# A change to a kernel

A Trainium2 kernel in raw Bass. Each change is traced through the code before it is run; then its result is given, and at the end why.

## The inputs

The reference program's inputs, by name, type and shape:

~~~text
x: float32 [8, 256, 128]
ctx_1024: float32 [8, 64, 128]
mask_1x1xSxS2_fk1: float32 [1, 1, 256, 64]
mask_BxSxS2_bk1: bool [8, 256, 64]
L0_xattn_wq: float32 [128, 128]
L0_xattn_bq: float32 [128]
L0_xattn_wk: float32 [128, 128]
L0_xattn_bk: float32 [128]
L0_xattn_wv: float32 [128, 128]
L0_xattn_bv: float32 [128]
L0_xattn_wo: float32 [128, 128]
L0_xattn_bo: float32 [128]
L0_ffn_n1_w: float32 [128]
L0_ffn_n2_w: float32 [128]
L0_ffn_wq: float32 [128, 128]
L0_ffn_wk: float32 [128, 128]
L0_ffn_wv: float32 [128, 128]
L0_ffn_wo: float32 [128, 128]
L0_ffn_qn_w: float32 [8]
L0_ffn_kn_w: float32 [8]
L0_ffn_gate_w: float32 [4, 128]
L0_ffn_e0_up: float32 [256, 128]
L0_ffn_e0_down: float32 [128, 256]
L0_ffn_e1_w1: float32 [256, 128]
L0_ffn_e1_w2: float32 [256, 128]
L0_ffn_e1_down: float32 [128, 256]
L0_ffn_e2_l1: float32 [256, 128]
L0_ffn_e2_l2: float32 [256, 256]
L0_ffn_e2_l3: float32 [256, 256]
L0_ffn_e2_l4: float32 [128, 256]
L0_ffn_e3_down: float32 [128, 128]
L0_ffn_e3_up: float32 [256, 128]
L0_ffn_e3_out: float32 [128, 256]
L1_xattn_wq: float32 [16, 128, 64]
L1_xattn_bq: float32 [16, 64]
L1_xattn_wk: float32 [16, 128, 64]
L1_xattn_bk: float32 [16, 64]
L1_xattn_wv: float32 [16, 128, 64]
L1_xattn_bv: float32 [16, 64]
L1_xattn_wo: float32 [1024, 128]
L1_xattn_bo: float32 [128]
L1_ffn_gate_w: float32 [128, 8]
L1_ffn_w1: float32 [8, 128, 512]
L1_ffn_w3: float32 [8, 128, 512]
L1_ffn_w2: float32 [8, 512, 128]
L2_xattn_Wq: float32 [128, 128]
L2_xattn_bq: float32 [128]
L2_xattn_Wk: float32 [128, 128]
L2_xattn_bk: float32 [128]
L2_xattn_Wv: float32 [128, 128]
L2_xattn_bv: float32 [128]
L2_xattn_Wo: float32 [128, 128]
L2_xattn_bo: float32 [128]
L2_ffn_Wg: float32 [8, 128]
L2_ffn_W1: float32 [8, 256, 128]
L2_ffn_W2: float32 [8, 256, 128]
L2_ffn_W3: float32 [8, 128, 256]
L3_xattn_w_cq: float32 [128]
L3_xattn_b_cq: float32 []
L3_xattn_w_c: float32 [128]
L3_xattn_b_c: float32 []
L3_xattn_w_q: float32 [128]
L3_xattn_b_q: float32 []
L3_xattn_W_l: float32 [128, 512]
L3_xattn_b_l: float32 [128]
L3_ffn_gate_w: float32 [64, 128]
L3_ffn_gate_bias: float32 [64]
L3_ffn_eg_w: float32 [64, 64, 128]
L3_ffn_eu_w: float32 [64, 64, 128]
L3_ffn_ed_w: float32 [64, 128, 64]
L3_ffn_sg_w: float32 [128, 128]
L3_ffn_su_w: float32 [128, 128]
L3_ffn_sd_w: float32 [128, 128]
~~~

## The kernel

This version passes the check below. Parts that the changes do not touch are left out, as marked.

~~~python
from contextlib import ExitStack
import concourse.bass as bass
from concourse import mybir
F32 = mybir.dt.float32
F32R = mybir.dt.float32r
BF16 = mybir.dt.bfloat16
U8 = mybir.dt.uint8
ALU = mybir.AluOpType
ACT = mybir.ActivationFunctionType
X = mybir.AxisListType.X
P = 128
B, S, D = 8, 256, 128
KEYS = 64
TILES = B * S // P
TPB = S // P
HEADS = 16
HD = D // HEADS
GROUP = 4
GROUPS = TILES // GROUP
# ... lines 20 to 22 left out
def wait(eng, sem, value):
    if not isinstance(value, int) or value > 0:
        eng.wait_ge(sem, value)
def ds(i, n):
    return bass.ds(i * n, n)
class Memory:
    def __init__(self, nc, stack, tag=""):
        self.nc, self.stack, self.tag = nc, stack, tag
    def sb(self, name, shape, dt=F32):
        return self.stack.enter_context(self.nc.sbuf_tensor(self.tag + name, shape, dt))
    def ps(self, name, cols=512):
        return self.stack.enter_context(self.nc.psum_tensor(self.tag + name, [P, cols], F32))
    def sem(self, name):
        handle = self.stack.enter_context(self.nc.semaphore(self.tag + name))
        if self.tag:
            SPENT.append(handle.num)
        return handle
SPENT = []
def clear_spent(nc):
# ... lines 42 to 47 left out
                while n < len(nums) and nums[n] == nums[0] + n:
                    n += 1
                pool.sem_clear(range(nums[0], nums[0] + n))
                nums = nums[n:]
# ... lines 52 to 58 stand in the diff
        stats = m.sb("stats", [P, TILES, 6])
        sum2, dif, ssq, mean, dif2, var, std, rstd, std2, rstd2 = (m.sb(n, [P, TILES]) for n in (
            "sum2", "dif", "ssq", "mean", "dif2", "var", "std", "rstd", "std2", "rstd2"))
        scratch = m.sb("scratch", [P, 1])
        zn = [m.sb(f"zn{i}", [P, GROUP, D]) for i in range(2)]
        ps_t = [m.ps(f"ps_t{i}") for i in range(2)]
        E = gate_w.shape[1] if gate_w is not None else 0
        ps_g = m.ps("ps_g", max(512, TILES * E)) if gate_w is not None else None
        var_ready, std_ready, rstd2_ready = m.sem("var_ready"), m.sem("std_ready"), m.sem("rstd2_ready")
        normed, turned = m.sem("normed"), m.sem("turned")
        evacuated, logits_done, high_ready = m.sem("evacuated"), m.sem("logits_done"), m.sem("high_ready")
# ... lines 70 to 73 left out
        def _(dve):
            def low_part(g):
                cols = slice(g * 512, (g + 1) * 512)
                dve.wait_ge(high_ready, g + 1)
                nc.vector.tensor_tensor(parts[1][:, cols], out_T[:, cols], parts[0][:, cols], ALU.subtract)
# ... lines 79 to 101 left out
            for g in range(GROUPS):
# ... lines 103 to 121 left out
                if parts is not None and g > 0:
                    low_part(g - 1)
            if parts is not None:
                low_part(GROUPS - 1)
            if gate_w is not None:
                dve.wait_ge(logits_done, 1)
# ... lines 128 to 133 stand in the diff
                act.wait_ge(var_ready, half + 1)
                last = nc.scalar.activation(std[:, h], var[:, h], ACT.Sqrt, scale=root[0], bias=root[1])
                if out_natural is not None:
                    last = nc.scalar.activation(std2[:, h], var[:, h], ACT.Sqrt, scale=second[0], bias=second[1])
                last.then_inc(std_ready, 1)
            for g in range(GROUPS):
# ... lines 140 to 142 left out
                if parts is not None:
                    act.wait_ge(evacuated, g + 1)
                    nc.scalar.activation(parts[0][:, g * 512:(g + 1) * 512], out_T[:, g * 512:(g + 1) * 512], ACT.Copy)\
                        .then_inc(high_ready, 1)
# ... lines 147 to 150 left out
        def _(pe):
# ... lines 152 to 168 left out
            if gate_w is not None:
                router(GROUPS - 1).then_inc(logits_done, 1)
# ... lines 171 to 181 left out
def rotate(eng, step, lags=LAGS):
# ... lines 183 to 191 left out
def project_small(nc, tag, w, zT, ctx2T, ident, qT_all, kT_all, v2_all):
    with ExitStack() as stack:
# ... lines 194 to 197 left out
        q_done, q_out, k_done, v_done = m.sem("q_done"), m.sem("q_out"), m.sem("k_done"), m.sem("v_done")
# ... lines 199 to 226 left out
def attend_small(nc, tag, x, w, qT_all, kT_all, v2_all, ident, headmask, scale, neg=None, loads=None):
    with ExitStack() as stack:
# ... lines 229 to 240 left out
        ps_t = m.ps("ps_t", 1024)
# ... lines 242 to 307 left out
        def _(act):
            act.wait_ge(zeroed, 1)
            def step(t, r, b):
                p = r % 2
                if live(t, 0) and p == 0:
                    wait(act, o_done, t - 2)
                    for half in range(2):
                        rows = slice(64 * half, 64 * half + 64)
                        out = vaug[r // 2][rows, :].rearrange("p (j c) -> p j c", c=NA + 16)
                        src = v2_all[rows, bass.ds(b, 1), :].rearrange("p a (j e d) -> p (a j) e d", e=2, d=HD)
# ... lines 318 to 404 left out
def attend_wide(nc, tag, x, w, zT, kT_all, vT_all, ident, neg, ident_b, loads=None):
    scale = 0.125
    with ExitStack() as stack:
# ... lines 408 to 418 left out
        ps_t = m.ps("ps_t", 1024)
# ... lines 420 to 559 left out
def project_self(nc, tag, w, zT, ident, q_all, k_all, v_all, eps_tile):
    HALF = TILES // 2
    with ExitStack() as stack:
# ... lines 563 to 568 left out
        ps_t = {n: [m.ps(f"ps_{n}{i}") for i in range(2)] for n in "qk"}
        (p_done, sq_ready, ms_ready, root_ready, inverse_ready, n_ready, t_done, high_ready, low_ready) = (
            m.sem(n) for n in ("p_done", "sq_ready", "ms_ready", "root_ready", "inverse_ready", "n_ready", "t_done",
                               "high_ready", "low_ready"))
# ... lines 573 to 602 left out
        def _(act):
# ... lines 604 to 613 left out
            def high(t):
                act.wait_ge(t_done, t + 1)
                for n in "qk":
                    last = nc.scalar.activation(out_of[n][:, t, :, :].rearrange("p g c -> p (g c)"),
                                                ps_t[n][t % 2][0:ROWS, :], ACT.Copy, scale=w[n + "n"][:, 0:1])
                last.then_inc(high_ready, 1)
# ... lines 620 to 643 left out
        def _(dve):
# ... lines 645 to 652 left out
            def low(t):
                dve.wait_ge(high_ready, t + 1)
                for n in "qk":
                    r = low_rows[n]
                    part = out_of[n][r, t, :, :].rearrange("p g c -> p (g c)")
# ... lines 658 to 669 left out
def attend_self(nc, tag, x2, w, q_all, k_all, v_all, ident, groupmask, causal, ident_b):
    scale = float(HD) ** -0.5
    NA = D + HEADS
    CH = 12
    with ExitStack() as stack:
# ... lines 675 to 686 left out
        ps_t = [m.ps(f"ps_t{i}") for i in range(2)]
# ... lines 688 to 703 left out
        def alive(n, lag):
            return not isinstance(n, int) or 0 <= n - lag < B * CH
# ... lines 706 to 735 left out
        def _(pool):
            def fill(b):
# ... lines 738 to 746 left out
                for kb in range(2):
                    out = vaug[kb][:, :].rearrange("p (h c) -> p h c", c=NA + HD)[:, :, 0:HD]
                    src = v_all[:, bass.ds(b * 2 + kb, 1), :].rearrange("p a (h d) -> p (a h) d", d=HD)
# ... lines 750 to 807 left out
        def _(act):
            def step(n, r, b):
# ... lines 810 to 814 left out
                if alive(n, 0):
                    act.wait_ge(sub_done, n + 1)
                    nc.scalar.activation(sm[r % 3][:, :], sm[r % 3][:, :], ACT.Exp, scale=scale).then_inc(p_ready, 1)
                if found := finishing(TURN, r, b):
# ... lines 819 to 821 left out
                    nc.scalar.activation(onT[:, :], ps_w[:, 0:P], ACT.Copy).then_inc(onT_ready, 1)
            rotate_chunks(act, step, 8)
        @block.vector
        def _(dve):
# ... lines 826 to 832 left out
            def step(n, r, b):
                if alive(n, 0):
                    heads = 4 if r < 4 else 2
                    dve.wait_ge(s_done, n + 1)
                    wait(dve, t_done, n - 2)
# ... lines 838 to 840 left out
                    nc.vector.tensor_tensor(sm[r % 3][:, :].rearrange("p (h k) -> p h k", h=heads), s3,
                                            mx[r % 2][:, 0:heads].unsqueeze(2).broadcast_to([P, heads, 512 // heads]),
                                            ALU.subtract).then_inc(sub_done, 1)
                if found := finishing(NORMALISE, r, b):
                    par, tile = found
                    dve.wait_ge(pv_done, (b if r == 7 else b - 1) * CH + (4 if par == 0 else CH))
# ... lines 847 to 853 left out
                if found := finishing(ADD, r, b):
# ... lines 855 to 857 left out
                    nc.vector.tensor_tensor(row, row, ps_w[:, P + KEEP:2 * P], ALU.add).then_inc(x_done, 1)
            rotate_chunks(dve, step, 8)
def attend_two_way(nc, tag, x, w, zT, ctxT, ctx_nat, ident, ones, many):
    with ExitStack() as stack:
# ... lines 862 to 884 left out
        (wq_ready, qrow_done, set_up, slots_ready, s_done, sub_done, exp_done, a_ready, a_turned, aT_ready,
         row_sub, row_exp, row_ready, c_done, c2q_ready, ready, o_done, x_done, bias_added) = (m.sem(n) for n in (
# ... lines 887 to 890 left out
        block.sync(many.loads)
        @block.gpsimd
        def _(pool):
            def bias(i):
                for t in range(2 * TPB):
                    row = x[:, bass.ds(i * 2 * TPB + t, 1), :].rearrange("p a b -> p (a b)")
# ... lines 897 to 909 stand in the diff
            nc.tensor.matmul(ps_q[:, :], wq_bc[:, :], ctxT[:, :], start=True, stop=True).then_inc(qrow_done, 1)
            pe.wait_ge(set_up, 1)
            with pe.Fori(0, B // 2) as i:
                for r in two:
# ... lines 914 to 931 left out
                for r in two:
                    pe.wait_ge(ready, i * 2 + r + 1)
                    for j in range(TPB):
                        cols = slice(j * P, (j + 1) * P)
                        out = ps_s[r][:, S + j * P:S + (j + 1) * P]
                        nc.tensor.matmul(out, zs[r][:, cols], w14[r][:, :], start=True, stop=False)
                        nc.tensor.matmul(out, c2q[r][:, cols], w["wl"][:, 1, :], start=False, stop=False)
                        last = nc.tensor.matmul(out, prod[r][:, cols], w["wl"][:, 2, :], start=False, stop=True)
# ... lines 940 to 946 stand in the diff
                    nc.scalar.activation(flat, flat, ACT.Exp).then_inc(exp_done, 1)
                for r in two:
                    act.wait_ge(a_turned, i * 2 + r + 1)
                    nc.scalar.activation(aT[r][:, :], ps_a[r][0:KEYS, 0:S], ACT.Copy).then_inc(aT_ready, 1)
                    act.wait_ge(row_sub, i * 2 + r + 1)
                    nc.scalar.activation(row[r][:, :], row[r][:, :], ACT.Exp).then_inc(row_exp, 1)
# ... lines 953 to 958 stand in the diff
            nc.vector.tensor_tensor(const[:, :], w["b_q"][:, 0:1], w["b_c"][:, 0:1], ALU.add).then_inc(wq_ready, 1)
            nc.vector.tensor_scalar(R[:, 0:B * KEYS], ctxT[:, :], w["w_cq"][:, 0:1], w["w_c"][:, 0:1],
                                    ALU.mult, ALU.add)
            nc.vector.memset(R[:, B * KEYS:], 0.0)
            dve.drain()
            nc.vector.tensor_tensor(const[:, :], const[:, :], w["b_cq"][:, 0:1], ALU.add)
            dve.drain()
            dve.wait_ge(qrow_done, 1)
            nc.vector.tensor_scalar(qrow[:, :], ps_q[:, :], const[:, 0:1], None, ALU.add).then_inc(set_up, 1)
            dve.drain()
            with dve.Fori(0, B // 2) as i:
# ... lines 970 to 1004 left out
                for r in two:
# ... lines 1006 to 1012 left out
                    nc.vector.tensor_tensor(prod[r][:, :], zs[r][:, :], c2q[r][:, :], ALU.mult).then_inc(ready, 1)
# ... lines 1014 to 1019 left out
def top2_gates(nc, m, dve, act_sem, dve_sem, L, e, G, E, rank, eps):
# ... lines 1021 to 1038 left out
    nc.vector.tensor_tensor(e[:, :, :], L[:, :, :], wide(mx), ALU.subtract).then_inc(dve_sem, 1)
# ... lines 1040 to 1055 left out
    nc.vector.scalar_tensor_tensor(out=s2[:, :], in0=s1[:, :], scalar=eps, in1=s2[:, :], op0=ALU.mult, op1=ALU.add)
    dve.drain()
    nc.vector.reciprocal(s2[:, :], s2[:, :])
    dve.drain()
# ... lines 1060 to 1145 stand in the diff
                        if u >= 2:
                            pe.wait_ge(h_ready, p * U + u - 1)
                        rhs = [part[:, g * 512:(g + 1) * 512] for part in z]
                        for bank, name in ((ps_a[u % 2], "w1"), (ps_b[u % 2], "w3")):
                            lhs = [part[name][e][:, f * P:(f + 1) * P] for part in (weights.high, weights.low)]
                            three_passes(nc, bank[:, :], lhs, rhs).then_inc(up_done, 1)
                        if k > 0:
                            down(k - 1, f)
                for f in range(NF):
                    down(K - 1, f)
        @block.scalar
        def _(act):
            act.wait_ge(logits_shifted, 1)
# ... lines 1159 to 1169 stand in the diff
            with dve.Fori(0, E // 2) as p:
                def add(k):
                    dve.wait_ge(down_done, p * K + k + 1)
                    for j in range(GROUP):
                        t = (k % GROUPS) * GROUP + j
                        last = nc.vector.scalar_tensor_tensor(
                            out=x[:, t, :], in0=ps_y[k % 2][:, j * D:(j + 1) * D],
# ... lines 1177 to 1192 stand in the diff
    HID = ("a0", "a1", "u0", "u1", "b0", "b1", "g0", "v0", "g1", "v1", "c0", "c1", "d0", "p0", "p1")
    ORDER = HID[:13] + ("y0", "p0", "p1", "y1", "y2", "y3")
    ACT_OPS = ("a0", "a1", "u0", "u1", "b0", "b1", "g0", "g1", "c0", "c1", "d0", "p0", "p1")
    NB = 5
# ... lines 1197 to 1200 left out
    with ExitStack() as stack:
        m = Memory(nc, stack, tag)
        h = {n: m.sb("h_" + n, [P, 512]) for n in ACT_OPS + ("m0", "m1")}
        G = m.sb("G", [P, TILES, 4])
        gate_exp = m.sb("gate_exp", [P, TILES, 4])
        ps_h = [m.ps(f"ps_h{i}") for i in range(NB)]
        ps_y = [m.ps(f"ps_y{i}") for i in range(2)]
        logits_shifted, gates_exp = m.sem("logits_shifted"), m.sem("gates_exp")
        block_done, act_done, gated_done, down_done, added = (m.sem(n) for n in (
# ... lines 1210 to 1212 left out
        def wait_for(eng, names, g):
            gated = [int(n[1]) + 1 for n in names if n[0] == "m"]
            acts = [ACT_OPS.index(n) + 1 for n in names if n[0] != "m"]
            if gated:
                eng.wait_ge(gated_done, g * 2 + max(gated))
            if acts:
                eng.wait_ge(act_done, g * len(ACT_OPS) + max(acts))
        @block.tensor
        def _(pe):
            with pe.Fori(0, GROUPS) as g:
                for name in ORDER:
                    if name in DOWN:
                        inputs, wn, e = DOWN[name]
                        pe.wait_ge(added, g * 4 + max(0, e - 1))
# ... lines 1227 to 1231 left out
                        last.then_inc(down_done, 1)
# ... lines 1233 to 1240 left out
                    cols = slice(int(name[1]) * P, int(name[1]) * P + P)
# ... lines 1242 to 1250 left out
        def _(act):
            act.wait_ge(logits_shifted, 1)
            e_flat = gate_exp[:, :, :].rearrange("p a b -> p (a b)")
            nc.scalar.activation(e_flat, e_flat, ACT.Exp).then_inc(gates_exp, 1)
            with act.Fori(0, GROUPS) as g:
                for name in ACT_OPS:
                    act.wait_ge(block_done, g * len(HID) + HID.index(name) + 1)
                    gate = name[0] == "g"
                    nc.scalar.activation(h[name][:, :], bank[name][:, :], ACT.Tanh if gate else ACT.Gelu,
                                         scale=0.5 if gate else 1.0).then_inc(act_done, 1)
        @block.vector
        def _(dve):
            top2_gates(nc, m, dve, gates_exp, logits_shifted, L, gate_exp, G, 4, rank, 1.0e-8)
            with dve.Fori(0, GROUPS) as g:
                for k in range(2):
# ... lines 1266 to 1271 left out
                    nc.vector.scalar_tensor_tensor(out=out, in0=tanh, scalar=0.5, in1=bank[f"v{k}"][:, :],
                                                   op0=ALU.mult, op1=ALU.mult).then_inc(gated_done, 1)
                for e in range(4):
                    dve.wait_ge(down_done, g * 4 + e + 1)
                    for j in range(GROUP):
                        row = x2[:, bass.ds(g * GROUP + j, 1), KEEP:D].rearrange("p a b -> p (a b)")
                        last = nc.vector.scalar_tensor_tensor(
                            out=row, in0=ps_y[e % 2][:, j * D + KEEP:(j + 1) * D],
                            scalar=G[:, bass.ds(g * GROUP + j, 1), e], in1=row, op0=ALU.mult, op1=ALU.add)
                    last.then_inc(added, 1)
                    dve.drain()
            nc.vector.tensor_tensor(x[:, :, :], x[:, :, :], x2[:, :, :], ALU.add)
# ... lines 1284 to 1311 stand in the diff
def experts_many(nc, tag, x, z, L, bias, weights, ident):
    E, W, GRP = 64, 64, 8
    ALL = E + 2
    CE = 6
    CH = ALL // CE
    NC = CE * W
    NBK = NC // P
    SENTINEL = 3.0e38
    PAIR = 2 * CH
    with ExitStack() as stack:
        m = Memory(nc, stack, tag)
# ... lines 1323 to 1329 stand in the diff
        cand = m.sb("cand", [P, TILES, ALL])
        rest = m.sb("rest", [P, TILES, ALL])
        top = m.sb("top", [P, TILES, 8])
        den = m.sb("den", [P, TILES])
        ps_a = [m.ps(f"ps_a{i}") for i in range(2)]
# ... lines 1335 to 1344 stand in the diff
                step(c, c, 0)
            with eng.Fori(1, TILES // 2) as i:
                for c in range(PAIR):
                    step(i * PAIR + c, c, i)
            for c in range(lags):
                step(TILES * CH + c, c, TILES // 2)
        def alive(n, lag):
            return not isinstance(n, int) or 0 <= n - lag < TILES * CH
        def back(c, lag):
            return (c - lag) % PAIR
        @block.tensor
        def _(pe):
            def step(n, c, i):
# ... lines 1358 to 1364 stand in the diff
                if alive(n, 0):
                    if c % CH == 0:
                        pe.wait_ge(z_ready, i * 2 + c // CH + 1)
                    wait(pe, h_ready, n - 1)
                    cols = slice(c % CH * NC, (c % CH + 1) * NC)
                    lhs = [part[:, :] for part in zs[c // CH]]
                    three_passes(nc, ps_a[c % 2][:, 0:NC], lhs, [w[:, cols] for w in weights.gate]).then_inc(a_done, 1)
# ... lines 1372 to 1384 stand in the diff
        def _(act):
            act_in = L[:, :, :].rearrange("p a b -> p (a b)")
            nc.scalar.activation(act_in, act_in, ACT.Sigmoid).then_inc(scores_ready, 1)
            def step(n, c, i):
                if alive(n, 0):
                    act.wait_ge(a_done, n + 1)
                    wait(act, h_ready, n - 1)
                    nc.scalar.activation(s[c % 2][:, :], ps_a[c % 2][:, 0:NC], ACT.Silu).then_inc(s_ready, 1)
                if alive(n, 2):
# ... lines 1394 to 1400 stand in the diff
            def tokens(tile, slot):
                for part in range(2):
                    last = nc.gpsimd.tensor_copy(zs[slot][part][:, :], z[part][:, ds(tile, P)])
                last.then_inc(z_ready, 1)
            tokens(0, 0)
            tokens(1, 1)
            pool.wait_ge(gates_ready, 1)
            def step(n, c, i):
                pool.wait_ge(h_ready, n + 1)
                h3 = h[c % 2][:, :].rearrange("p (e i) -> p e i", i=W)
                gate = G[:, bass.ds(i * 2 + c // CH, 1), c % CH * CE:(c % CH + 1) * CE].rearrange("p a b -> p (a b)")
                nc.gpsimd.tensor_tensor(h3, h3, gate.unsqueeze(2).broadcast_to([P, CE, W]), ALU.mult)\
                    .then_inc(g_ready, 1)
            for c in range(CH + 2):
                step(c, c, 0)
            with pool.Fori(1, TILES // 2) as i:
                n0 = i * PAIR - PAIR
                pool.wait_ge(b_done, n0 + CH)
# ... lines 1419 to 1421 left out
                for c in range(CH + 2):
                    if c == 2:
                        pool.wait_ge(b_done, n0 + PAIR)
# ... lines 1425 to 1429 left out
        def _(dve):
            flat = lambda a: a.rearrange("p a b -> p (a b)")
            dve.wait_ge(scores_ready, 1)
# ... lines 1433 to 1464 left out
            nc.vector.tensor_tensor(G[:, :, 0:E], rest[:, :, 0:E],
                                    den[:, :].unsqueeze(2).broadcast_to([P, TILES, E]), ALU.mult)
            nc.vector.memset(G[:, :, E:ALL], 1.0).then_inc(gates_ready, 1)
            def step(n, c, i):
                if alive(n, 0):
                    dve.wait_ge(s_ready, n + 1)
                    dve.wait_ge(b_done, n + 1)
# ... lines 1472 to 1477 stand in the diff
                    row = x[:, bass.ds(i * 2 if half == 0 else i * 2 - 1, 1), :].rearrange("p a b -> p (a b)")
                    nc.vector.tensor_tensor(row, row, ps_y[half][:, 0:D], ALU.add).then_inc(added, 1)
            rotate_chunks(dve, step, 3)
def arrive(nc, sem, value):
    with nc.Block() as block:
        @block.sync
        def _(sp):
            sp.wait_ge(sem, value)
def build(nc, A, out, stages=99):
    with ExitStack() as top:
        m = Memory(nc, top)
        x = m.sb("x", [P, TILES, D])
        zT = m.sb("zT", [P, TILES * P])
        ident = m.sb("ident", [P, P])
        headmask = m.sb("headmask", [P, HEADS])
        rank = m.sb("rank", [P, 8])
        groupmask = m.sb("groupmask", [ROWS, HG])
        ones = m.sb("ones", [1, P])
        zero = m.sb("zero", [P, 1])
        eps = m.sb("eps", [P, 3])
        logits = {E: m.sb(f"logits{E}", [P, TILES, E]) for E in (4, 8)}
# ... lines 1499 to 1510 left out
        x_loaded = [m.sem(f"x_loaded{g}") for g in range(GROUPS)]
        ident_loaded, first_loaded, soon_loaded, later_loaded = (m.sem(n) for n in (
            "ident_loaded", "first_loaded", "soon_loaded", "later_loaded"))
        stored = m.sem("stored")
        root_ln, root_rms = (1.0, eps[:, 0:1]), (1.0, eps[:, 1:2])
# ... lines 1516 to 1550 left out
        with nc.Block() as block:
            @block.sync
            def _(sp):
                for g in range(GROUPS):
# ... lines 1555 to 1557 left out
                    if g == 0:
                        sp.dma_start(ident[:, :], A["ident"]).then_inc(ident_loaded, 16)
# ... lines 1560 to 1571 left out
        idn, hm = ident[:, :], headmask[:, :]
        def finish():
            with nc.Block() as block:
                @block.sync
                def _(sp):
                    sp.dma_start(out.rearrange("(t p) d -> p t d", p=P), x[:, :, :]).then_inc(stored, 16)
                    sp.wait_ge(stored, 16)
        normalise(nc, "n0_", x, idn, root_ln, zT, arrived=x_loaded, ident_loaded=ident_loaded, then=ACT.Exp,
                  loads=load(first, first_loaded))
        with ExitStack() as stack:
            ms = Memory(nc, stack, "su_")
            ps_c = ms.ps("ps_c")
            turned, masked, copied = ms.sem("turned"), ms.sem("masked"), ms.sem("copied")
# ... lines 1585 to 1638 left out
        if stages >= 4:
            with ExitStack() as stack:
                mw = Memory(nc, stack, "w1_")
                weights = StreamedExperts(nc, mw, zero[:, 0:1], 8, 4, A["L1w1"], A["L1w3"], A["L1w2"])
# ... lines 1643 to 1645 left out
                experts_gated(nc, "e1_", x, z, logits[8], rank, weights)
        early.close()
        clear_spent(nc)
        if stages >= 5:
            normalise(nc, "n6_", x, idn, root_ln, zT, then=ACT.Exp)
            with ExitStack() as stack:
                ml = Memory(nc, stack, "a2_")
# ... lines 1653 to 1658 stand in the diff
                weights = StreamedExperts(nc, mw, zero[:, 0:1], 8, 2, A["L2w1"], A["L2w3"], A["L2w2"])
# ... lines 1660 to 1673 stand in the diff
            experts_many(nc, "e3_", x, z, logits[64], bias3[:, :], many, idn)
        finish()
def lay_out(i):
    import numpy as np
    c = lambda a: np.ascontiguousarray(a)
    rows = lambda v: c(np.broadcast_to(v.reshape(1, -1), (P, v.size)))
    col = lambda v: c(v.reshape(-1, 1))
    split = lambda a: c(a.reshape(-1, P, a.shape[-1]).transpose(1, 0, 2))
    f = {k: np.asarray(v) for k, v in i.items()}
    a = {"x": f["x"].reshape(-1, D), "ctx": f["ctx_1024"].reshape(-1, D),
# ... lines 1684 to 1688 left out
         "rank": np.tile(np.arange(8, 0, -1, dtype=np.float32), (P, 1)),
# ... lines 1690 to 1710 left out
    down = lambda w: c(w.reshape(8, -1, P, D).transpose(0, 2, 1, 3).reshape(8, P, -1))
# ... lines 1712 to 1723 left out
    down = np.concatenate([f["L3_ffn_ed_w"].transpose(0, 2, 1).reshape(-1, D), f["L3_ffn_sd_w"].T])
# ... lines 1725 to 1738 left out
~~~

## The check

Each version is built for the chip and then run in the instruction-level simulator with its race detector on. The run must end, and the outputs must be finite and agree with the reference within bounds. A version can fail by a data race, a semaphore race, a deadlock, NaN or inf, wrong values, a read of memory that it has not written, or a refusal by the build. The simulator fills memory that was never written with NaN and refuses most reads of bytes that still belong to an earlier tile. The race detector takes semaphore waits and drains, with what follows from them, as order. Queue order serves between TensorE's matmuls and transposes, except in the row-tile case below; on another engine it does not order a compute instruction's write after an earlier compute instruction's read, whatever the distance. It also counts as data races, when nothing orders them, two engines on one PSUM bank and 32-partition quadrant, reads included; two matmuls from different row tiles of one tiling mode into one bank and quadrant; and two Pool instructions in which different Q7 cores both read or both write the same 16 partitions, the cores being counted from each operand's start partition. A wait on an engine's compute instruction covers its earlier compute instructions. Most reads of SBUF or PSUM bytes last written under another tensor's name are refused, padding included.

## Change 1, to the kernel above

~~~diff
--- before.py
+++ after.py
@@ -52,7 +52,7 @@
     SPENT.clear()
 def normalise(nc, tag, src, ident, root, out_T, center=True, second=None, out_natural=None, channel_scale=1.0,
               gate_w=None, logits=None, arrived=None, ident_loaded=None, then=None, loads=None, parts=None,
-              meanwhile=None):
+              meanwhile=None, before=None):
     HALF = TILES // 2
     with ExitStack() as stack:
         m = Memory(nc, stack, tag)
@@ -128,6 +128,8 @@
                 nc.vector.tensor_copy(logits[:, :, :], ps_g[:, 0:TILES * E].rearrange("p (a b) -> p a b", b=E))
         @block.scalar
         def _(act):
+            if before is not None:
+                before(act)
             nc.scalar.activation(scratch[:, :], root[1], ACT.Sqrt)
             for half in range(2):
                 h = slice(half * HALF, (half + 1) * HALF)
@@ -897,13 +899,14 @@
                     last = nc.gpsimd.tensor_tensor(row, row, w["b_l"][:, :], ALU.add)
                 last.then_inc(bias_added, 1)
             with pool.Fori(0, B // 2) as i:
+                pool.wait_ge(many.high_made, i + 1)
                 pool.wait_ge(x_done, i * 2)
                 for r in two:
                     nc.gpsimd.tensor_copy(zs[r][:, :], zT[:, ds(i * 2 + r, S)])
                     nc.gpsimd.tensor_copy(cn[r][:, :], ctx_nat[:, bass.ds(i * 2 + r, 1), :]
                                           .rearrange("p a b -> p (a b)")).then_inc(slots_ready, 1)
                 bias(i)
-                many.split(pool, i)
+                many.make_low(pool, i)
         @block.tensor
         def _(pe):
             pe.wait_ge(wq_ready, 1)
@@ -940,7 +943,7 @@
                     last.then_inc(o_done, 1)
         @block.scalar
         def _(act):
-            with act.Fori(0, B // 2) as i:
+            def pair(i):
                 for r in two:
                     act.wait_ge(sub_done, i * 2 + r + 1)
                     flat = a[r][:, :, :].rearrange("p a b -> p (a b)")
@@ -953,6 +956,10 @@
                 for r in two:
                     act.wait_ge(c_done, i * 2 + r + 1)
                     nc.scalar.activation(c2q[r][:, :], ps_c[r][:, 0:S], ACT.Copy).then_inc(c2q_ready, 1)
+            with act.Fori(0, B // 2 - 1) as i:
+                pair(i)
+                many.make_high(act, i + 1)
+            pair(B // 2 - 1)
         @block.vector
         def _(dve):
             nc.vector.tensor_copy(wq_bc[:, :], w["w_q"][:, 0:1].broadcast_to([P, P]))
@@ -1060,86 +1067,113 @@
     nc.vector.tensor_tensor(G[:, :, :], sel[:, :, :], wide(s2), ALU.mult)
     dve.drain()
 class StreamedExperts:
+    NAMES = ("w1", "w3", "w2")
     def __init__(self, nc, m, zero, E, NF, w1, w3, w2):
-        self.zero = zero
-        self.nc, self.E, self.NF, self.src = nc, E, NF, (w1, w3, w2)
-        self.raw = {n: [m.sb(f"{n}_{i}", [P, NF * P]) for i in range(2)] for n in ("w1", "w3", "w2")}
-        self.high = {n: [m.sb(f"{n}h_{i}", [P, NF * P], F32R) for i in range(2)] for n in ("w1", "w3")}
-        self.low = {n: [m.sb(f"{n}l_{i}", [P, NF * P], F32R) for i in range(2)] for n in ("w1", "w3")}
+        self.nc, self.zero, self.E, self.NF, self.src = nc, zero, E, NF, (w1, w3, w2)
+        slots = lambda n, dt: [m.sb(f"{n}_{i}", [P, NF * P], dt) for i in range(2)]
+        self.raw = {n: slots(n, F32) for n in self.NAMES}
+        self.high = {n: slots(n + "h", F32R) for n in self.NAMES}
+        self.low = {n: slots(n + "l", F32R) for n in self.NAMES}
         self.loaded = [m.sem(f"w_loaded{i}") for i in range(2)]
         self.low_made = m.sem("low_made")
     def load(self, sp, p, e):
-        for name, src in zip(("w1", "w3", "w2"), self.src):
+        for name, src in zip(self.NAMES, self.src):
             sp.dma_start(self.raw[name][e][:, :], src[bass.ds(p * 2 + e, 1)].rearrange("a p n -> p (a n)"))\
                 .then_inc(self.loaded[e], 16)
-    def split(self, pool, p, e):
-        pool.wait_ge(self.loaded[e], p * 48 + 48)
-        for name in ("w1", "w3"):
-            self.nc.gpsimd.tensor_tensor(self.high[name][e][:, :], self.raw[name][e][:, :],
-                                         self.zero.broadcast_to([P, self.NF * P]), ALU.add)
-        pool.drain()
-        for name in ("w1", "w3"):
-            last = self.nc.gpsimd.tensor_tensor(self.low[name][e][:, :], self.raw[name][e][:, :],
-                                                self.high[name][e][:, :], ALU.subtract)
-        last.then_inc(self.low_made, 1)
+    def split_step(self, pool, e, i):
+        name = self.NAMES[i % 3]
+        raw, high, low = (w[name][e][:, :] for w in (self.raw, self.high, self.low))
+        if i < 3:
+            self.nc.gpsimd.tensor_tensor(high, raw, self.zero.broadcast_to([P, self.NF * P]), ALU.add)
+            return
+        if i == 3:
+            pool.drain()
+        last = self.nc.gpsimd.tensor_tensor(low, raw, high, ALU.subtract)
+        if i == 5:
+            last.then_inc(self.low_made, 1)
     def first_loads(self, sp):
         for e in range(2):
             self.load(sp, 0, e)
     def first_splits(self, pool):
         for e in range(2):
-            self.split(pool, 0, e)
+            pool.wait_ge(self.loaded[e], 48)
+            for i in range(6):
+                self.split_step(pool, e, i)
 def three_passes(nc, out, lhs, rhs, start=True, stop=True):
-    nc.tensor.matmul(out, lhs[1], rhs[0], start=start, stop=False)
-    nc.tensor.matmul(out, lhs[0], rhs[1], start=False, stop=False)
-    return nc.tensor.matmul(out, lhs[0], rhs[0], start=False, stop=stop)
-def experts_gated(nc, tag, x, z, L, rank, weights):
+    nc.tensor.matmul(out, lhs[1], rhs[0], start=start, stop=False, skip_group_check=True)
+    nc.tensor.matmul(out, lhs[0], rhs[1], start=False, stop=False, skip_group_check=True)
+    return nc.tensor.matmul(out, lhs[0], rhs[0], start=False, stop=stop, skip_group_check=True)
+def experts_gated(nc, tag, x, z, L, rank, weights, then_load=None):
     E, NF = weights.E, weights.NF
     U = 2 * GROUPS * NF
     K = 2 * GROUPS
+    RING = 4
     with ExitStack() as stack:
         m = Memory(nc, stack, tag)
         s = [m.sb(f"s{i}", [P, 512]) for i in range(2)]
-        h = [m.sb(f"h{i}", [P, NF, 512]) for i in range(2)]
+        h = [m.sb(f"h{i}", [P, 512]) for i in range(RING)]
+        h_high = [m.sb(f"h_high{i}", [P, NF, 512], F32R) for i in range(2)]
+        h_low = [m.sb(f"h_low{i}", [P, NF, 512], F32R) for i in range(2)]
         G = m.sb("G", [P, TILES, E])
         e_gates = m.sb("e_gates", [P, TILES, E])
         ps_a = [m.ps(f"ps_a{i}") for i in range(2)]
         ps_b = [m.ps(f"ps_b{i}") for i in range(2)]
         ps_y = [m.ps(f"ps_y{i}") for i in range(2)]
         logits_shifted, gates_exp = m.sem("logits_shifted"), m.sem("gates_exp")
-        up_done, s_ready, h_ready, down_done, added = (m.sem(n) for n in (
-            "up_done", "s_ready", "h_ready", "down_done", "added"))
+        up_done, s_ready, h_ready, high_ready, low_even, low_odd, down_done, added = (m.sem(n) for n in (
+            "up_done", "s_ready", "h_ready", "high_ready", "low_even", "low_odd", "down_done", "added"))
         block = stack.enter_context(nc.Block())
+        def wait_low(eng, p, u):
+            eng.wait_ge(low_even if u % 2 == 0 else low_odd, p * (U // 2) + u // 2 + 1)
+        def low_part(engine, u):
+            k, f = u // NF, u % NF
+            return engine.tensor_tensor(h_low[k % 2][:, f, :], h[u % RING][:, :], h_high[k % 2][:, f, :], ALU.subtract)
         @block.sync
         def _(sp):
             with sp.Fori(1, E // 2) as p:
                 for e in range(2):
-                    sp.wait_ge(down_done, p * K - K + (e + 1) * GROUPS)
+                    sp.wait_ge(weights.low_made, p * 2 - 1 + e)
                     weights.load(sp, p, e)
+            if then_load is not None:
+                then_load(sp)
         @block.gpsimd
         def _(pool):
-            with pool.Fori(1, E // 2) as p:
-                for e in range(2):
-                    pool.wait_ge(up_done, p * 2 * U - 2 * U + (e + 1) * U)
-                    weights.split(pool, p, e)
+            steps = 6 // (3 * NF // 2)
+            def one_pass(p, second, next_first):
+                for u in range(1, U, 2):
+                    k, f = u // NF, u % NF
+                    pool.wait_ge(high_ready, p * U + u + 1)
+                    low_part(nc.gpsimd, u).then_inc(low_odd, 1)
+                    for e, wanted, at in ((1, second, 1), (0, next_first, GROUPS + 1)):
+                        if not wanted or not at <= k < at + 3:
+                            continue
+                        if k == at and f == 1:
+                            pool.wait_ge(weights.loaded[e], p * 48 + (48 if e == 1 else 96))
+                            pool.wait_ge(down_done, p * K + (0 if e == 1 else GROUPS))
+                        for i in range(steps):
+                            weights.split_step(pool, e, ((k - at) * NF // 2 + f // 2) * steps + i)
+            one_pass(0, False, True)
+            with pool.Fori(1, E // 2 - 1) as p:
+                one_pass(p, True, True)
+            one_pass(E // 2 - 1, True, False)
         @block.tensor
         def _(pe):
             with pe.Fori(0, E // 2) as p:
                 def down(k, f):
-                    if f == 0:
-                        if k >= 2:
-                            pe.wait_ge(added, p * K + k - 1)
-                    pe.wait_ge(h_ready, p * U + k * NF + f + 1)
-                    w2 = weights.raw["w2"][k // GROUPS]
+                    if f == 0 and k >= 2:
+                        pe.wait_ge(added, p * K + k - 1)
+                    wait_low(pe, p, k * NF + f)
+                    e = k // GROUPS
+                    rhs = [w["w2"][e][:, f * D:(f + 1) * D] for w in (weights.high, weights.low)]
                     for j in range(GROUP):
-                        last = nc.tensor.matmul(ps_y[k % 2][:, j * D:(j + 1) * D], h[k % 2][:, f, j * P:(j + 1) * P],
-                                                w2[:, f * D:(f + 1) * D], start=f == 0 and j == 0, stop=f == NF - 1,
-                                                skip_group_check=True)
+                        lhs = [part[k % 2][:, f, j * P:(j + 1) * P] for part in (h_high, h_low)]
+                        last = three_passes(nc, ps_y[k % 2][:, j * D:(j + 1) * D], lhs, rhs, f == 0 and j == 0,
+                                            f == NF - 1)
                     if f == NF - 1:
                         last.then_inc(down_done, 1)
                 for k in range(K):
                     e, g = k // GROUPS, k % GROUPS
                     if g == 0:
-                        pe.wait_ge(weights.loaded[e], p * 48 + 48)
                         pe.wait_ge(weights.low_made, p * 2 + e + 1)
                     for f in range(NF):
                         u = k * NF + f
@@ -1159,11 +1193,20 @@
             e_flat = e_gates[:, :, :].rearrange("p a b -> p (a b)")
             nc.scalar.activation(e_flat, e_flat, ACT.Exp).then_inc(gates_exp, 1)
             with act.Fori(0, E // 2) as p:
+                def high(u):
+                    k, f = u // NF, u % NF
+                    act.wait_ge(h_ready, p * U + u + 1)
+                    if k >= 2 and f == 0:
+                        act.wait_ge(down_done, p * K + k - 1)
+                    nc.scalar.activation(h_high[k % 2][:, f, :], h[u % RING][:, :], ACT.Copy).then_inc(high_ready, 1)
                 for u in range(U):
                     act.wait_ge(up_done, p * 2 * U + 2 * u + 1)
                     if u >= 2:
                         act.wait_ge(h_ready, p * U + u - 1)
                     nc.scalar.activation(s[u % 2][:, :], ps_a[u % 2][:, :], ACT.Silu).then_inc(s_ready, 1)
+                    if u > 0:
+                        high(u - 1)
+                high(U - 1)
         @block.vector
         def _(dve):
             top2_gates(nc, m, dve, gates_exp, logits_shifted, L, e_gates, G, E, rank, 0.0)
@@ -1177,16 +1220,18 @@
                             scalar=G[:, t, bass.ds(p * 2 + k // GROUPS, 1)], in1=x[:, t, :],
                             op0=ALU.mult, op1=ALU.add)
                     last.then_inc(added, 1)
-                for k in range(K):
-                    for f in range(NF):
-                        u = k * NF + f
-                        dve.wait_ge(s_ready, p * U + u + 1)
-                        dve.wait_ge(up_done, p * 2 * U + 2 * u + 2)
-                        if k >= 2 and f == 0:
-                            dve.wait_ge(down_done, p * K + k - 1)
-                        nc.vector.tensor_tensor(h[k % 2][:, f, :], s[u % 2][:, :], ps_b[u % 2][:, :], ALU.mult)\
-                            .then_inc(h_ready, 1)
-                    if k > 0:
+                for u in range(U):
+                    k, f = u // NF, u % NF
+                    dve.wait_ge(s_ready, p * U + u + 1)
+                    dve.wait_ge(up_done, p * 2 * U + 2 * u + 2)
+                    if u >= RING:
+                        wait_low(dve, p, u - RING)
+                    nc.vector.tensor_tensor(h[u % RING][:, :], s[u % 2][:, :], ps_b[u % 2][:, :], ALU.mult)\
+                        .then_inc(h_ready, 1)
+                    if u % 2 == 1:
+                        dve.wait_ge(high_ready, p * U + u)
+                        low_part(nc.vector, u - 1).then_inc(low_even, 1)
+                    if f == NF - 1 and k > 0:
                         add(k - 1)
                 add(K - 1)
 def experts_mixed(nc, tag, x, x2, w, zT, L, rank):
@@ -1284,28 +1329,28 @@
 class ManyExperts:
     PIECES = 4
     def __init__(self, nc, m, cols, eg, eu, ed):
-        self.nc, self.src, self.ed_src = nc, (eg, eu), ed
+        self.nc, self.src = nc, (eg, eu, ed)
         self.piece = cols // self.PIECES
-        self.raw = [m.sb(n, [P, self.piece]) for n in ("eg_raw", "eu_raw")]
-        self.gate = [m.sb(n, [P, cols], F32R) for n in ("eg_high", "eg_low")]
-        self.up = [m.sb(n, [P, cols], F32R) for n in ("eu_high", "eu_low")]
-        self.down = m.sb("ed", [P, cols // P, D])
-        self.loaded, self.low_made, self.down_loaded = (m.sem(n) for n in ("loaded", "low_made", "down_loaded"))
+        self.raw = [m.sb(n + "_raw", [P, self.piece]) for n in ("eg", "eu", "ed")]
+        self.loaded, self.high_made, self.low_made = (m.sem(n) for n in ("loaded", "high_made", "low_made"))
+    def make_room(self, m):
+        self.gate, self.up, self.down = self.parts = [
+            [m.sb(n + part, [P, self.piece * self.PIECES], F32R) for part in ("_high", "_low")]
+            for n in ("eg", "eu", "ed")]
     def load_piece(self, sp, i):
         for raw, src in zip(self.raw, self.src):
             sp.dma_start(raw[:, :], src[:, bass.ds(i * self.piece, self.piece)]).then_inc(self.loaded, 16)
     def loads(self, sp):
-        self.load_piece(sp, 0)
-        sp.dma_start(self.down[:, :, :].rearrange("p a b -> p (a b)"), self.ed_src).then_inc(self.down_loaded, 16)
         with sp.Fori(1, self.PIECES) as i:
             sp.wait_ge(self.low_made, i)
             self.load_piece(sp, i)
-    def split(self, pool, i):
-        pool.wait_ge(self.loaded, i * 32 + 32)
-        for raw, (high, _) in zip(self.raw, (self.gate, self.up)):
-            self.nc.gpsimd.tensor_copy(high[:, bass.ds(i * self.piece, self.piece)], raw[:, :])
-        pool.drain()
-        for raw, (high, low) in zip(self.raw, (self.gate, self.up)):
+    def make_high(self, act, i):
+        act.wait_ge(self.loaded, i * 48 + 48)
+        for raw, (high, _) in zip(self.raw, self.parts):
+            last = self.nc.scalar.activation(high[:, bass.ds(i * self.piece, self.piece)], raw[:, :], ACT.Copy)
+        last.then_inc(self.high_made, 1)
+    def make_low(self, pool, i):
+        for raw, (high, low) in zip(self.raw, self.parts):
             cols = bass.ds(i * self.piece, self.piece)
             last = self.nc.gpsimd.tensor_tensor(low[:, cols], raw[:, :], high[:, cols], ALU.subtract)
         last.then_inc(self.low_made, 1)
@@ -1323,7 +1368,7 @@
         zs = [[m.sb(f"zs_{part}{i}", [P, P], F32R) for part in ("high", "low")] for i in range(2)]
         s = [m.sb(f"s{i}", [P, NC]) for i in range(2)]
         h = [m.sb(f"h{i}", [P, NC]) for i in range(2)]
-        hT = [m.sb(f"hT{i}", [P, NC]) for i in range(2)]
+        hT_high, hT_low = ([m.sb(f"hT_{part}{i}", [P, NC], F32R) for i in range(2)] for part in ("high", "low"))
         G = m.sb("G", [P, TILES, ALL])
         grp = m.sb("grp", [P, TILES, 12])
         grp_rest = m.sb("grp_rest", [P, TILES, 12])
@@ -1335,10 +1380,10 @@
         ps_b = [m.ps(f"ps_b{i}") for i in range(2)]
         ps_t = [m.ps(f"ps_t{i}") for i in range(2)]
         ps_y = [m.ps(f"ps_y{i}") for i in range(2)]
-        (scores_ready, gates_ready, z_ready, a_done, b_done, s_ready, h_ready, g_ready, t_done, hT_ready,
-         down_done, added) = (m.sem(n) for n in (
+        (scores_ready, gates_ready, z_ready, a_done, b_done, s_ready, h_ready, g_ready, t_done,
+         hT_high_ready, hT_low_ready, down_done, added) = (m.sem(n) for n in (
              "scores_ready", "gates_ready", "z_ready", "a_done", "b_done", "s_ready", "h_ready", "g_ready",
-             "t_done", "hT_ready", "down_done", "added"))
+             "t_done", "hT_high_ready", "hT_low_ready", "down_done", "added"))
         block = stack.enter_context(nc.Block())
         def rotate_chunks(eng, step, lags):
             for c in range(PAIR):
@@ -1358,7 +1403,7 @@
                 if alive(n, 2):
                     k = back(c, 2)
                     pe.wait_ge(g_ready, n - 1)
-                    wait(pe, hT_ready, n - 3)
+                    wait(pe, hT_low_ready, n - 3)
                     for j in range(NBK):
                         last = nc.tensor.transpose(ps_t[k % 2][:, j * P:(j + 1) * P], h[k % 2][:, j * P:(j + 1) * P], ident)
                     last.then_inc(t_done, 1)
@@ -1372,13 +1417,14 @@
                     three_passes(nc, ps_b[c % 2][:, 0:NC], lhs, [w[:, cols] for w in weights.up]).then_inc(b_done, 1)
                 if alive(n, 3):
                     k = back(c, 3)
-                    pe.wait_ge(hT_ready, n - 2)
+                    pe.wait_ge(hT_low_ready, n - 2)
                     if k % CH == 0:
                         wait(pe, added, i * 2 + k // CH - 1)
                     for j in range(NBK):
-                        last = nc.tensor.matmul(ps_y[k // CH][:, 0:D], hT[k % 2][:, j * P:(j + 1) * P],
-                                                weights.down[:, NBK * (k % CH) + j, :],
-                                                start=k % CH == 0 and j == 0, stop=k % CH == CH - 1 and j == NBK - 1)
+                        at = NBK * (k % CH) + j
+                        last = three_passes(nc, ps_y[k // CH][:, 0:D], [hT[k % 2][:, j * P:(j + 1) * P] for hT in (hT_high, hT_low)],
+                                            [w[:, at * D:(at + 1) * D] for w in weights.down],
+                                            k % CH == 0 and j == 0, k % CH == CH - 1 and j == NBK - 1)
                     last.then_inc(down_done, 1)
             rotate_chunks(pe, step, 3)
         @block.scalar
@@ -1394,7 +1440,8 @@
                     act.wait_ge(t_done, n - 1)
                     k = back(c, 2)
                     wait(act, down_done, n - 3)
-                    nc.scalar.activation(hT[k % 2][:, :], ps_t[k % 2][:, 0:NC], ACT.Copy).then_inc(hT_ready, 1)
+                    nc.scalar.activation(hT_high[k % 2][:, :], ps_t[k % 2][:, 0:NC], ACT.Copy)\
+                        .then_inc(hT_high_ready, 1)
             rotate_chunks(act, step, 3)
         @block.gpsimd
         def _(pool):
@@ -1472,6 +1519,11 @@
                     wait(dve, t_done, n - 1)
                     nc.vector.tensor_tensor(h[c % 2][:, :], s[c % 2][:, :], ps_b[c % 2][:, 0:NC], ALU.mult)\
                         .then_inc(h_ready, 1)
+                if alive(n, 2):
+                    k = back(c, 2)
+                    dve.wait_ge(hT_high_ready, n - 1)
+                    nc.vector.tensor_tensor(hT_low[k % 2][:, :], ps_t[k % 2][:, 0:NC], hT_high[k % 2][:, :],
+                                            ALU.subtract).then_inc(hT_low_ready, 1)
                 if alive(n, 3) and back(c, 3) % CH == CH - 1:
                     half = back(c, 3) // CH
                     dve.wait_ge(down_done, n - 2)
@@ -1653,6 +1705,7 @@
                 qT_all, kT_all, v2_all = ml.sb("qT", [P, TILES * P]), ml.sb("kT", [P, B * KEYS]), ml.sb("v2", [P, B, D])
                 project_small(nc, "p2_", small2, zT, ctx2T, idn, qT_all, kT_all, v2_all)
                 attend_small(nc, "t2_", x, small2, qT_all, kT_all, v2_all, idn, hm, HD ** -0.5)
+        many = ManyExperts(nc, m, 66 * 64, A["L3eg"], A["L3eu"], A["L3ed"])
         if stages >= 6:
             with ExitStack() as stack:
                 mw = Memory(nc, stack, "w2_")
@@ -1660,14 +1713,13 @@
                 z = [mw.sb(n, [P, TILES * P], F32R) for n in ("z_high", "z_low")]
                 normalise(nc, "n7_", x, idn, root_ln, zT, gate_w=gate2, logits=logits[8], then=ACT.Exp, parts=z,
                           loads=weights.first_loads, meanwhile=weights.first_splits)
-                experts_gated(nc, "e2_", x, z, logits[8], rank, weights)
+                experts_gated(nc, "e2_", x, z, logits[8], rank, weights, lambda sp: many.load_piece(sp, 0))
         clear_spent(nc)
-        many = ManyExperts(nc, m, 66 * 64, A["L3eg"], A["L3eu"], A["L3ed"])
+        many.make_room(m)
         if stages >= 7:
-            normalise(nc, "n8_", x, idn, root_ln, zT, then=ACT.Exp)
+            normalise(nc, "n8_", x, idn, root_ln, zT, then=ACT.Exp, before=lambda act: many.make_high(act, 0))
             attend_two_way(nc, "t3_", x, two_way, zT, ctxT, ctx_nat, idn, ones[:, :], many)
         if stages >= 8:
-            arrive(nc, many.down_loaded, 16)
             z = [m.sb(n, [P, TILES * P], F32R) for n in ("z_high", "z_low")]
             logits[64] = m.sb("logits64", [P, TILES, 64])
             normalise(nc, "n9_", x, idn, root_ln, zT, gate_w=gate3, logits=logits[64], then=ACT.Sigmoid, parts=z)
~~~

### Trace

1. The diff, hunk by hunk.
   - `normalise` gains `before`, called first on ScalarE.
   - `attend_two_way`: Pool waits `many.high_made` and calls `make_low`. ScalarE's loop becomes `pair(i)` plus `make_high(act, i + 1)` for i = 0..2, then `pair(3)`.
   - `StreamedExperts`: `w2` also gets F32R high and low slots; `split` becomes six `split_step`s.
   - `three_passes`: gains `skip_group_check`.
   - `experts_gated`: `h` is a ring of 4, with `h_high`/`h_low`, new semaphores `high_ready`, `low_even`, `low_odd`, and Pool's `one_pass`. `down` uses three passes, ScalarE gets `high(u)`, and DVE gets even low parts.
   - `ManyExperts`: three raw pieces, `make_room`, high parts on ScalarE, low parts on Pool.
   - `experts_many`: `hT_high` on ScalarE, `hT_low` on DVE, and three passes for down.
   - `build`: `many` is made earlier, piece 0 is loaded at the end of `e2_`, and `arrive` goes.

2. `many` pieces. Each is 4224 / 4 = 1056 columns, three DMAs of 16, so 48 per piece. `make_high(act, i)` waits `i * 48 + 48`. Piece 0 is loaded by `many.load_piece(sp, 0)`, piece i by `sp.wait_ge(self.low_made, i)`. Could raw be overwritten while ScalarE still reads it? `low_made` = i follows Pool's `make_low(i - 1)`, which follows `high_made` >= i, so both readers are finished. The semaphores carry no tag, so `clear_spent` leaves them alone. Closed.

3. Does the two-way block cycle? Pool at i = 0 needs `high_made` >= 1, made in `n8_` by `before`. ScalarE runs `pair(0)`, then needs `loaded` 96, which needs `low_made` 1. The printed part of Pool's i = 0 trip waits on nothing later than `high_made` 1 and `x_done` 0. At i = 3 Pool needs `high_made` 4, given by the third trip's `make_high(3)`. The counts meet. The omitted lines of `bias` show no wait in what is printed.

4. `down` in `experts_many`. The column index reaches `at` = 3 * 10 + 2 = 32, so 33 * 128 = 4224 columns, the exact width. `hT_low` reads `ps_t` and one SBUF tensor; a VectorE instruction may take one PSUM tensor input (the Trainium skill, PSUM page). ScalarE's read of the same bank precedes it through `hT_high_ready`, and the next transpose waits `hT_low_ready`. Closed.

5. `experts_gated`, loads. SP waits `p * 2 - 1 + e`: 1 and 2 at p = 1, both from `first_splits`; 3 and 4 at p = 2; 5 and 6 at p = 3. Pool's passes give 3 in pass 0 (e = 0 of pair 1), 4 and 5 in pass 1, 6 and 7 in pass 2, 8 in pass 3. PE asks `p * 2 + e + 1`: 3 and 4 for pair 1, up to 8. The numbering is consistent. Raw `w2` is now read only by the splits, so dropping the `down_done` wait from SP leaves no reader unguarded.

6. Slot reuse. For e = 1 Pool waits `down_done` >= p * 8, all of the previous pair. For e = 0 it waits p * 8 + 4, after downs 0..3, which PE issues after their ups. The overwritten parts are free. Closed.

7. The ring. DVE at u >= 4 waits the low part of u - 4, which itself follows `high(u - 4)`. For u < 4 of the next pair, `add(K - 1)` has waited all the downs of the pair, and each `down` waited its low part. `h_high` for k >= 2 waits `down_done` k - 1; for k = 0, 1 the wait on `h_ready` follows that same `add`. Pool and DVE write different f slices and inherit that order through `high_ready`. Closed.

8. Pair 0 for progress, NF = 4, U = 32. PE at u = 16 (k = 4) needs `low_made` >= 2, already given by `first_splits`. ScalarE at u runs Silu(u), then `high(u - 1)`. DVE at odd u needs `high_ready` = u, that is `high(u - 1)`, which follows Silu(u); PE's up(u) does not wait for it. `down(k - 1, f)` at u = 4k + f needs the low part of u - 4; `high(u - 4)` follows Silu(u - 3). Pair 0 advances. Pool's e = 0 steps run at u = 21, 23, 25, 27, 29, 31, and the final `high(U - 1)` after ScalarE's loop releases u = 31, so `low_made` reaches 3 and pair 1 starts.

9. Pair 1, where `second` is true. `steps` = 6 // (3 * 4 // 2) = 1. With `at` = 1 the indices `((k - at) * NF // 2 + f // 2) * steps + i` are 0, 1 at k = 1 (u = 5, 7), 2, 3 at k = 2 (u = 9, 11), and 4, 5 at k = 3 (u = 13, 15). Index 5 increments `low_made` to 4, and belongs to Pool's u = 15 trip. What comes before it there? `pool.wait_ge(high_ready, p * U + u + 1)`, that is 32 + 16, so `high(15)` of this pair.

10. When does ScalarE run `high(15)`? Not in trip 15, which ends with `high(14)`. Trip 16 first does `act.wait_ge(up_done, p * 2 * U + 2 * u + 1)`, i.e. 64 + 33, then Silu(16), then `high(15)`. So `high(15)` needs PE's first matmul group of u = 16.

11. When does PE issue u = 16? That is k = 4, g = 0, and before the f loop stands `pe.wait_ge(weights.low_made, p * 2 + e + 1)` = 4. Is any other increment able to supply it? `low_made` comes only from step 5 of a split: 2 from `first_splits`, 1 from pass 0, and the fourth is the one of step 9. After up(15) PE runs only `down(2, 3)`, which increments `down_done`, not `up_done`; `up_done` stays at 64 + 32.

12. The cycle closes: PE waits for `low_made` 4, Pool for `high_ready` 48, and ScalarE for `up_done` 97, which PE would make. Can timing avoid it? No: each queue reaches its wait in its own program order and no count arrives otherwise. Pool cannot run step 5 earlier, because the wait and `low_part` precede it in the same trip. For NF = 2 in `e2_` the same shape appears: step 5 sits at u = 7, and `high(7)` follows Silu(8), behind PE's k = 4 wait.

13. Space. The many-expert parts grow from 92,928 to 114,048 bytes per partition. The left-out tensors keep the total from being formed, so no finding rests there.

14. Weighing. The pieces of `many`, the `hT` split, the slot reuse and the ring close. The three-way wait in pair 1 of `e1_` is met on every schedule and comes before any later stage runs. No data race or unwritten read was found before it. The forecast is a hang in the first `experts_gated`, at k = 4 of its second pair.

Verdict before the run: it deadlocks (chance of passing: 3 in 100).

### Result

The version deadlocked.

~~~text
DeadlockException: Deadlock detected!
simulate(): machine quiescent with 7 timeline(s) still parked — deadlock:
  Core 0: PE waits for PL, PL waits for ACT, ACT waits for PE.
  The program has branches, so an instruction said to be still to come may never run.
  Core 0: PE is stuck at I-5071 (RegisterAlu, just before kernel.py:1103): w1_low_made (Sem219) is 3 and must be >= 4. PL I-4651 (TensorTensor, kernel.py:1091) would add 1, but comes 1 instruction after I-4650, where PL is stuck; 2 more instructions would add to it.
  Core 0: PL is stuck at I-4650 (TensorTensor, kernel.py:1130): e1_high_ready (Sem233) is 47 and must be >= 48. ACT I-5537 (Activation, kernel.py:1201) adds 1 on each pass of its loop, and ACT is stuck in that loop at I-5675; 31 more instructions would add to it.
  Core 0: ACT is stuck at I-5675 (EventSemaphore, just before kernel.py:1206): e1_up_done (Sem230) is 96 and must be >= 97. PE I-4754 (Matmult, kernel.py:1105) adds 1 on each pass of its loop, and PE is stuck in that loop at I-5071; 63 more instructions would add to it.
  Core 0: SP is stuck at I-11622 (FusedRegOps, just before kernel.py:1081): w1_low_made (Sem219) is 3 and must be >= 4. PL I-4651 (TensorTensor, kernel.py:1091) would add 1, but comes 1 instruction after I-4650, where PL is stuck; 2 more instructions would add to it.
  Core 0: DVE is stuck at I-6138 (RegisterAlu, just before kernel.py:1229): e1_s_ready (Sem231) is 48 and must be >= 49. ACT I-5527 (Activation, kernel.py:1206) adds 1 on each pass of its loop, and ACT is stuck in that loop at I-5675; 31 more instructions would a
~~~

## Trying a fix

Steps 9 to 12 found it: PE wants w1_low_made 4 and has 3, Pool wants e1_high_ready 48 and has 47, ACT wants e1_up_done 97 and has 96. The second expert's split must end before Pool's u = 15 trip; starting it at k = 0 also mends NF = 2.

~~~diff
--- before.py
+++ after.py
@@ -1145,5 +1145,5 @@
                     pool.wait_ge(high_ready, p * U + u + 1)
                     low_part(nc.gpsimd, u).then_inc(low_odd, 1)
-                    for e, wanted, at in ((1, second, 1), (0, next_first, GROUPS + 1)):
+                    for e, wanted, at in ((1, second, 0), (0, next_first, GROUPS + 1)):
                         if not wanted or not at <= k < at + 3:
                             continue
~~~

Step 5 now falls at u = 11 for NF = 4 and u = 5 for NF = 2. Their high parts follow Silu(12) and Silu(6), both before k = 4. The waits on loaded and down_done move to u = 1; the previous pair's work satisfies both, so slot reuse stays guarded. No space changes. The remaining risk is a fault in e2_, t3_ or e3_ that the early hang hid. Chance of passing: 85 in 100.

The patched version passed the check.

The pass confirms that the cycle is gone and that no second fault followed it; the patched version was not run on a chip. The patch cures the fault and adds no wait; Pool now asks for the second expert's load at k = 0 instead of k = 1. "must end before Pool's u = 15 trip" is false: step 5 could stay there if moved above that trip's `high_ready` wait, another place to mend.

## Why change 1 failed

The deciding rule comes from the code: each queue stops at its own wait, and no other increment can supply the count. Before the change `split` could not join such a ring. For e = 1 Pool waited for `loaded` and for the previous pair's `up_done`, and for nothing of the pair that PE was about to run. A chip would hang too (not run), since the debugging page of the Trainium skill lists an unsatisfiable set of semaphore waits as a cause of hangs.

The trace in hindsight. The forecast was right, and steps 9 to 12 decided it. One remark is false, though nothing turned on it: step 3 speaks of omitted lines of `bias`, but the listing and the diff together print that function whole, and it holds no wait. The result settles that pair 0 advances, as step 8 claimed, because `low_made` reached 3. Step 12's claim of the same cycle for NF = 2 in `e2_` was not run; the recount agrees, with index 5 at u = 7 and `high(7)` behind Silu(8). Step 3's conclusion that the two-way block does not cycle is borne out by the patched version, which ran it. Step 13 left the space total unformed; both versions were built, so the space sufficed.

To carry over. When background work is spread over a pipeline's trips, find the trip of its last step and add the lag of the engine that step waits on. If that engine in turn waits on the consumer, the result must fall before the consumer's wait on that work, checked in a steady-state pass as well as the first.
